# A change to a kernel

A Trainium2 kernel in Tile. Each change is traced through the code before it is run; then its result is given, and at the end why.

## The inputs

From the reference program:

~~~python
kernel_name = 'mk_decoder_preln_d4_seqx_r8_5da453'
~~~

The reference program's inputs, by name, type and shape:

~~~text
x: float32 [32, 128, 128]
ctx_1024: float32 [32, 128, 128]
mask_BxS2_ik0: int32 [32, 128]
mask_BxSxS2_fk0: float32 [32, 128, 128]
L0_attn_in_proj_w: float32 [800, 128]
L0_attn_conv_w: float32 [512, 4]
L0_attn_conv_b: float32 [512]
L0_attn_dt_bias: float32 [32]
L0_attn_A_log: float32 [32]
L0_attn_D_skip: float32 [32]
L0_attn_norm_w: float32 [256]
L0_attn_out_proj_w: float32 [128, 256]
L0_attn_ln_w: float32 [128]
L0_attn_ln_b: float32 [128]
L0_xattn_Wq1: float32 [128, 512]
L0_xattn_Wk1: float32 [128, 512]
L0_xattn_Wv1: float32 [128, 512]
L0_xattn_Wk2: float32 [128, 512]
L0_xattn_Wv2: float32 [128, 512]
L0_xattn_Wo: float32 [512, 128]
L0_xattn_bo: float32 [128]
L0_ffn_gate_w: float32 [16, 128]
L0_ffn_gate_bias: float32 [16]
L0_ffn_Wg: float32 [16, 64, 128]
L0_ffn_Wu: float32 [16, 64, 128]
L0_ffn_Wd: float32 [16, 128, 64]
L0_ffn_Ws_g: float32 [128, 128]
L0_ffn_Ws_u: float32 [128, 128]
L0_ffn_Ws_d: float32 [128, 128]
L1_attn_Wc_down: float32 [128, 64]
L1_attn_Wq_up: float32 [64, 128]
L1_attn_Wkv_up: float32 [64, 16]
L1_attn_Wc_proj: float32 [128, 128]
L1_xattn_Wq: float32 [128, 128]
L1_xattn_bq: float32 [128]
L1_xattn_Wk: float32 [128, 128]
L1_xattn_bk: float32 [128]
L1_xattn_Wv: float32 [128, 128]
L1_xattn_bv: float32 [128]
L1_xattn_Wo: float32 [128, 128]
L1_xattn_bo: float32 [128]
L1_ffn_rw1: float32 [128, 128]
L1_ffn_rb1: float32 [128]
L1_ffn_rw2: float32 [128, 8]
L1_ffn_rb2: float32 [8]
L1_ffn_ew1: float32 [8, 128, 256]
L1_ffn_eb1: float32 [8, 256]
L1_ffn_ew2: float32 [8, 256, 128]
L1_ffn_eb2: float32 [8, 128]
L2_attn_wq: float32 [128, 128]
L2_attn_bq: float32 [128]
L2_attn_wk: float32 [128, 128]
L2_attn_bk: float32 [128]
L2_attn_wv: float32 [128, 128]
L2_attn_bv: float32 [128]
L2_xattn_wq: float32 [128, 128]
L2_xattn_wk: float32 [128, 128]
L2_xattn_wv: float32 [128, 128]
L2_xattn_fc_w: float32 [128, 128]
L2_xattn_fc_b: float32 [128]
L2_xattn_rel_table: float32 [511, 16]
L2_ffn_Wr: float32 [128, 8]
L2_ffn_Wu: float32 [7, 128, 512]
L2_ffn_Wg: float32 [7, 128, 512]
L2_ffn_Wd: float32 [7, 512, 128]
L2_ffn_Wu_s: float32 [128, 512]
L2_ffn_Wg_s: float32 [128, 512]
L2_ffn_Wd_s: float32 [512, 128]
L3_attn_key_param: float32 [1, 32, 128]
L3_attn_Wq: float32 [128, 128]
L3_attn_bq: float32 [128]
L3_attn_Wk: float32 [128, 128]
L3_attn_bk: float32 [128]
L3_attn_Wv: float32 [128, 128]
L3_attn_bv: float32 [128]
L3_attn_Wo: float32 [128, 128]
L3_attn_bo: float32 [128]
L3_xattn_Wout: float32 [128, 128]
L3_xattn_bout: float32 [128]
L3_ffn_weight_q: int8 [128, 128]
L3_ffn_weight_scale: float32 [128]
L3_ffn_bias: float32 [128]
~~~

## The kernel

This version passes the check below. Parts that the changes do not touch are left out, as marked.

~~~python
from contextlib import ExitStack
import numpy as np
import concourse.bacc as bacc
import concourse.bass as bass
import concourse.tile as tile
from concourse import mybir
from concourse.bass_utils import run_bass_kernel_spmd
F32 = mybir.dt.float32
BF16 = mybir.dt.bfloat16
I32 = mybir.dt.int32
I8 = mybir.dt.int8
AF = mybir.ActivationFunctionType
ALU = mybir.AluOpType
# ... lines 14 to 19 stand in the diff
EPS = 1e-5
NEG = -(2.0**99)
class Columns:
    def __init__(self):
        self.at, self.parts, self.n = {}, [], 0
    def add(self, name, a):
        a = np.asarray(a)
        assert a.ndim == 2 and a.shape[0] <= 128, (name, a.shape)
        self.at[name] = (a.shape[0], self.n, a.shape[1])
        self.parts.append(a)
        self.n += a.shape[1]
    def array(self, rows=128):
        out = np.zeros((rows, self.n), np.float32)
        for a, (r, c, n) in zip(self.parts, self.at.values()):
            out[:r, c : c + n] = a
        return out
    def view(self, t, name, rows=None):
        r, c, n = self.at[name]
        return t[0 : rows or r, c : c + n]
def constants():
    p = np.arange(128)
    c = Columns()
# ... lines 42 to 50 stand in the diff
    for e in (4, 8, 16):
        i = np.arange(e)
        c.add(f"tri{e}", np.broadcast_to(((i[None, :] < i[:, None]) * 1.0).reshape(1, -1), (128, e * e)))
    c.add("ones", np.ones((128, 128)))
    c.add("nhalf", np.full((128, 4), -0.5))
    return c
def split(w):
    n = w.shape[0] // 128
    return w.reshape(n, 128, -1).transpose(1, 0, 2).reshape(128, -1)
def by_slot(w):
    o = np.zeros((w.shape[0], 4, 4, 4, 8), np.float32)
    for n in range(4):
        o[:, n, :, n] = w.reshape(-1, 4, 4, 8)[:, :, n]
    return o.reshape(-1, 512)
def layout(i):
    first, small, rows, wide = Columns(), Columns(), Columns(), Columns()
    w = i["L0_attn_in_proj_w"].T
    first.add("zd", np.concatenate([w[:, :256], w[:, 768:]], 1))
    first.add("xbc", w[:, 256:768])
# ... lines 70 to 98 stand in the diff
    small.add("x3_W", i["L3_xattn_Wout"].T)
    for name in ("L1_xattn_bq", "L2_attn_bq", "L2_attn_bk", "L3_attn_bq", "L3_attn_bk", "L1_ffn_rb1"):
        small.add(name, i[name][:, None])
    small.add("x1_bk", by_slot(i["L1_xattn_bk"][None])[0].reshape(4, 128).T)
    small.add("f1_eb1", split(i["L1_ffn_eb1"].reshape(-1)[:, None]))
# ... lines 104 to 106 left out
    small.add("f0_gate", i["L0_ffn_gate_w"].T)
    small.add("f0_sg", i["L0_ffn_Ws_g"].T)
    small.add("f0_su", i["L0_ffn_Ws_u"].T)
    small.add("f0_sd", i["L0_ffn_Ws_d"].T)
    units = []
# ... lines 112 to 124 left out
    for e in range(7):
        unit(i["L2_ffn_Wu"][e], i["L2_ffn_Wg"][e], split(i["L2_ffn_Wd"][e]))
    unit(i["L2_ffn_Wu_s"], i["L2_ffn_Wg_s"], split(i["L2_ffn_Wd_s"]))
    return first, small, wide, rows, np.concatenate(units, 1)
def program(ctx, tc, cols, x, ctxt, mask, drop, dfirst, dsmall, dwide, drows, dunits, dconst, drel, dwq, out):
    nc = tc.nc
    V, A, P, T, SY = nc.vector, nc.scalar, nc.gpsimd, nc.tensor, nc.sync
    cfirst, csmall, cwide, crows, cconst = cols
    const = ctx.enter_context(tc.tile_pool(name="const", bufs=1))
    units = ctx.enter_context(tc.tile_pool(name="units", bufs=5))
# ... lines 135 to 143 stand in the diff
        return big.tile(list(shape), dtype, tag="gbig", name="gbig", bufs=3)
# ... lines 145 to 155 stand in the diff
        return t.rearrange("p a b -> p (a b)")
    def bc(ap, axis, n):
        ap = ap.unsqueeze(axis)
        shape = list(ap.shape)
        shape[axis] = n
        return ap.to_broadcast(shape)
    turn = [0]
    def evac(o, p):
        turn[0] ^= 1
        if turn[0]:
            A.copy(o, p)
        else:
            V.tensor_copy(o, p)
    cs = const.tile([128, cconst.n], F32, name="cs")
    SY.dma_start(out=cs, in_=dconst)
    K = {n: cconst.view(cs, n) for n in cconst.at}
    ident = K["ident"]
    xg = []
# ... lines 174 to 178 left out
            w0 = units.tile([128, cfirst.n], F32, tag="unit", name="w0")
# ... lines 180 to 185 left out
    A.dma_start(out=ws, in_=dsmall)
    W0 = {n: cfirst.view(w0, n) for n in cfirst.at}
    WW = {n: cwide.view(ww, n, 128) for n in cwide.at}
    WR = {n: crows.view(wr, n) for n in crows.at}
    W = {n: csmall.view(ws, n) for n in csmall.at}
    U = {}
    def load_units(*which):
        for u in which:
            t = units.tile([128, UNIT], F32, tag="unit", name=f"u{u}") if u < 13 else gbig((128, UNIT))
            SY.dma_start(out=t, in_=dunits[:, u * UNIT : (u + 1) * UNIT])
            U[u] = t
    ones1 = K["ones"][0:1, :]
    ones4 = K["ones4"]
    onesb = const.tile([128, 128], BF16, name="onesb")
# ... lines 200 to 205 stand in the diff
        SY.dma_start(out=t, in_=ctxt[i * J : i * J + J].rearrange("b s d -> s b d"))
        return t
    def transposed(t, o, e=None):
        p = ps()
        for j in range(J):
# ... lines 211 to 224 stand in the diff
        xn = mid.tile([128, J, D], F32, tag="xn", name="xn", bufs=2)
        norm(xg[i], xn)
        xnT = mid.tile([128, 512], F32, tag="xnT", name="xnT", bufs=2)
        transposed(xn, xnT, A.copy)
        return xn, xnT
    def add_x(i, p):
        V.tensor_tensor(xg[i], xg[i], p, ALU.add)
    def add_out(i, oT):
        o = bmid()
        evac(o, oT)
# ... lines 235 to 238 left out
    def first_k(v, e, k):
# ... lines 240 to 244 left out
        tri = bc(K[f"tri{e}"], 1, J).rearrange("p a (i j) -> p a i j", i=e)
# ... lines 246 to 248 left out
        V.tensor_reduce(rank, gt, AX.X, ALU.add)
        V.tensor_scalar(sel, rank, k - 0.5, None, ALU.is_lt)
        return sel
    def by_expert(cw, e):
        p = ps()
        for j in range(J):
            T.transpose(p[0:e, j * 128 : (j + 1) * 128], cw[:, j, :], ident)
# ... lines 256 to 266 stand in the diff
                evac(o[:, n, :], p)
        return o
    def diagonal(v):
        ap = [list(a) for a in v.ap]
# ... lines 271 to 316 stand in the diff
            mm(p[:, j, :], yT[:, j * 128 : (j + 1) * 128], wo)
        if bo is not None:
            P.tensor_tensor(xg[i], xg[i], bc(bo, 1, J), ALU.add)
        add_x(i, p)
    def linearT(w, src, bias=None, scale=1.0):
        p = ps()
        mm(p, w, src)
        o = gmid()
        if bias is not None:
            A.activation(o, p, AF.Identity, bias=bias)
# ... lines 327 to 329 left out
    def head_values(src, w, bv):
        p = ps((128, J, 4, 4, 8))
        flat_p = p.rearrange("p j r n e -> p j (r n e)")
        for j in range(J):
            mm(flat_p[:, j], src[:, j * 128 : (j + 1) * 128], w)
        tiles = []
        for j in range(J):
            v = values_tile()
            if bv is None:
                evac(diagonal(v), p[:, j])
            else:
                V.tensor_tensor(diagonal(v), p[:, j], bv.rearrange("p (r n e) -> p r n e", r=4, n=4), ALU.add)
            tiles.append(v)
        return lambda j, r, n: flat(tiles[j][:, r, n])
    def layer0():
# ... lines 345 to 427 stand in the diff
            qT = gbig((128, 4, 512))
            kT = [gbig((128, 2, J, 256)) for _ in range(2)]
            for c in range(4):
                block = slice(c * 128, (c + 1) * 128)
                for n, src in ((0, xnT), (1, xnT), (2, ctxT[i])):
                    p = ps()
                    mm(p, ua[:, n * 512 : (n + 1) * 512][:, block], src)
                    if n == 0:
# ... lines 436 to 490 stand in the diff
        V.tensor_copy(pick, bc(ident[0:16, 0:16], 2, 64))
        for i in range(G):
            xn, xnT = layernorm(i)
            lg = ps((128, J, 16))
            for j in range(J):
                mm(lg[:, j, :], xnT[:, j * 128 : (j + 1) * 128], W["f0_gate"])
            sc, sf = small(J, 16), small(J, 16)
            A.activation(sc, lg, AF.Tanh, scale=0.5)
            V.tensor_scalar(sc, sc, 0.5, 0.5, ALU.mult, ALU.add)
            V.tensor_tensor(sf, sc, bc(WW["gate_bias"], 1, J), ALU.add)
# ... lines 501 to 508 left out
            V.tensor_tensor(s4, s4, bc(gm.rearrange("p j g -> p (j g)"), 2, 4), ALU.add)
            sel = first_k(sf, 16, 4)
            V.tensor_tensor(sel, sel, sc, ALU.mult)
            tot = small(J)
            V.tensor_reduce(tot, sel, AX.X, ALU.add)
            V.tensor_scalar(tot, tot, 1e-20, None, ALU.add)
            V.reciprocal(tot, tot)
            V.tensor_scalar(tot, tot, 2.5, None, ALU.mult)
            V.tensor_tensor(sel, sel, bc(tot, 2, 16), ALU.mult)
            cwT = by_expert(sel, 16)
# ... lines 519 to 525 stand in the diff
                A.activation(h, ph, AF.Silu)
                V.tensor_tensor(h, h, pu, ALU.mult)
                if c < 8:
                    pw = ps()
                    mm(pw, flat(pick[:, 2 * c : 2 * c + 2, :]), cwT)
                    V.tensor_tensor(h, h, pw, ALU.mult)
                mm(oT, wd[:, block] if c < 8 else W["f0_sd"], h, c == 0, c == 8)
# ... lines 533 to 569 stand in the diff
        downs += [U[7][:, e * 128 : (e + 1) * 128] for e in range(12)]
        for i in range(G):
            xn, xnT = layernorm(i)
            p = ps()
            mm(p, W["f1_rw1"], xnT)
            hT = gmid()
            A.activation(hT, p, AF.Silu, bias=W["L1_ffn_rb1"])
            lg = ps((128, J, 8))
            for j in range(J):
                mm(lg[:, j, :], hT[:, j * 128 : (j + 1) * 128], W["f1_rw2"], True, False)
# ... lines 580 to 583 left out
            V.tensor_reduce(m, l, AX.X, ALU.max)
            V.tensor_tensor(l, l, bc(m, 2, 8), ALU.subtract)
            A.activation(l, l, AF.Exp)
            V.tensor_tensor(sel, sel, l, ALU.mult)
            V.tensor_reduce(m, sel, AX.X, ALU.add)
            V.reciprocal(m, m)
            V.tensor_tensor(sel, sel, bc(m, 2, 8), ALU.mult)
            wT = by_expert(sel, 8)
            oT = acc()
# ... lines 593 to 600 stand in the diff
                    V.tensor_tensor(h, h, pw, ALU.mult)
                    mm(oT, downs[c], h, c == 0, False)
            mm(oT, W["f1_eb2"], wT, False, True)
            P.tensor_tensor(xg[i], xg[i], xn, ALU.add)
            add_out(i, oT)
    def softmax1(s, scale):
        m, rec = small(J), small(J)
        pr = bmid((128, J, 128))
        V.tensor_reduce(m, s, AX.X, ALU.max)
        V.tensor_tensor(pr, s, bc(m, 2, 128), ALU.subtract)
        A.activation(pr, pr, AF.Exp, scale=scale)
        V.tensor_reduce(rec, pr, AX.X, ALU.add)
        V.reciprocal(rec, rec)
        return pr, rec
    def layer6():
        for i in range(G):
# ... lines 617 to 624 stand in the diff
                mm(pv[:, j, :], ones1, WR["L2_attn_bv"], False, True)
                mm(s[:, j, :], qT[:, cols_j], kT[:, cols_j])
            v = gmid((128, J, 128))
            A.copy(v, pv)
            pr, rec = softmax1(s, 128**-0.5)
            prT = bmid()
            transposed(pr, prT, A.copy)
            o = ps((128, J, 128))
            for j in range(J):
                mm(o[:, j, :], prT[:, j * 128 : (j + 1) * 128], v[:, j, :])
            for j in range(J):
                V.scalar_tensor_tensor(xg[i][:, j, :], o[:, j, :], rec[:, j : j + 1], xg[i][:, j, :], ALU.mult, ALU.add)
    def layer7():
        rel = bbig((128, 16, 128))
        SY.dma_start(out=rel, in_=bass.AP(drel.tensor, 0, [[1, 128], [255, 16], [1, 128]]))
        flip = const.tile([128, 128], BF16, name="flip")
        V.tensor_copy(flip, K["flip"])
        rel12, rel3 = gbig((128, 2, 16, 128), BF16), const.tile([128, 16, 128], BF16, name="rel3")
        rels = [rel12[:, 0], rel12[:, 1], rel3]
        for n in range(3):
# ... lines 645 to 657 stand in the diff
            lg = ps((128, J, 8))
            for j in range(J):
                mm(lg[:, j, :], xnT[:, j * 128 : (j + 1) * 128], W["f2_Wr"])
            l, m = small(J, 8), small(J)
            V.tensor_reduce(m, lg, AX.X, ALU.max)
            V.tensor_tensor(l, lg, bc(m, 2, 8), ALU.subtract)
            A.activation(l, l, AF.Exp)
            V.tensor_reduce(m, l, AX.X, ALU.add)
            V.reciprocal(m, m)
            V.tensor_tensor(l, l, bc(m, 2, 8), ALU.mult)
# ... lines 668 to 671 left out
            oT = acc()
            for e in range(8):
                w = U[8 + e]
                if e < 7:
                    pw = ps()
                    mm(pw, bc(ident[0:8, e], 1, 128), wT)
                    xe = bmid()
                    V.tensor_tensor(xe, xnT, pw, ALU.mult)
                else:
# ... lines 681 to 687 stand in the diff
                    A.activation(h, ph, AF.Silu)
                    V.tensor_tensor(h, h, pu, ALU.mult)
                    mm(oT, w[:, 1024:1536][:, block], h, e == 0 and c == 0, e == 7 and c == 3)
            add_out(i, oT)
    def layer9():
        p = ps()
        mm(p[:, 0:32], W["a3_Wk"], W["a3_kp"])
        kf = const.tile([128, 32], F32, name="kf")
        A.activation(kf, p[:, 0:32], AF.Identity, bias=W["L3_attn_bk"])
        kb = const.tile([128, 16, 32], F32, name="kb")
# ... lines 698 to 706 left out
        keep = units.tile([128, 64, 32], BF16, tag="unit", name="keep")
        P.memset(keep, 1.0)
        P.memset(keep[:, :, 0:1], 0.0)
        for i in range(G):
            xn, xnT = layernorm(i)
            qT = linearT(W["a3_Wq"], xnT, W["L3_attn_bq"])
# ... lines 713 to 753 left out
            yT = gmid()
            evac(yT, yT_ps)
            by = yT.rearrange("p (n l) -> p l n", l=16)
            rows = gbig((32, 16, 16, 8))
# ... lines 758 to 765 left out
            yT = gmid((128, J, 16, 8))
# ... lines 767 to 774 left out
    def layer10():
        for i in range(G):
# ... lines 777 to 779 left out
            xn, xnT = layernorm(i)
            s = ps((128, J, 128))
            for j in range(J):
                cols_j = slice(j * 128, (j + 1) * 128)
                mm(s[:, j, :], xnT[:, cols_j], ctxT[i][:, cols_j])
            pr, rec = softmax1(s, 1.0 / 32)
            for j in range(J):
                V.scalar_tensor_tensor(pr[:, j, :], pr[:, j, :], rec[:, j : j + 1], dm[:, j, :], ALU.mult, ALU.mult)
            prT = bmid()
            transposed(pr, prT)
            o = ps()
            for j in range(J):
                cols_j = slice(j * 128, (j + 1) * 128)
                mm(o[:, cols_j], c_sb[:, j, :], prT[:, cols_j])
            yT = gmid()
            evac(yT, o)
            project(i, yT, W["x3_W"], WW["L3_xattn_bout"])
    def layer11():
# ... lines 798 to 802 left out
        for i in range(G):
            xn = mid.tile([128, J, D], F32, tag="xn", name="xn", bufs=2)
# ... lines 805 to 818 left out
            qT = gmid((128, 512), BF16)
# ... lines 820 to 835 left out
def kernel(**inputs):
    i = {k: np.asarray(v) for k, v in inputs.items()}
    first, small, wide, rows, units = layout(i)
    const = constants()
# ... lines 840 to 855 left out
    for name, a in arrays.items():
        a = np.ascontiguousarray(a)
        sent[f"in_{name}"] = a
        args.append(nc.dram_tensor(f"in_{name}", a.shape, mybir.dt.from_np(a.dtype), kind="ExternalInput").ap())
    args.append(nc.dram_tensor("out", (B, S, D), F32, kind="ExternalOutput").ap())
# ... lines 861 to 864 left out
~~~

## The check

Each version is built for the chip and then run in the instruction-level simulator with its race detector on. The run must end, and the outputs must be finite and agree with the reference within bounds. A version can fail by a data race, a semaphore race, a deadlock, NaN or inf, wrong values, a read of memory that it has not written, or a refusal by the build. The simulator fills memory that was never written with NaN and refuses most reads of bytes that still belong to an earlier tile. Tile gives a tile its slot at its first write; tiles of one tag take their slots in the order in which the code first writes them, while other ready work may be reordered; a deadlock over slots is found when the kernel is built. The race detector takes semaphore waits and drains, with what follows from them, as order. Queue order serves between TensorE's matmuls and transposes, except in the row-tile case below; on another engine it does not order a compute instruction's write after an earlier compute instruction's read, whatever the distance. It also counts as data races, when nothing orders them, two engines on one PSUM bank and 32-partition quadrant, reads included; two matmuls from different row tiles of one tiling mode into one bank and quadrant; and two Pool instructions in which different Q7 cores both read or both write the same 16 partitions, the cores being counted from each operand's start partition. A wait on an engine's compute instruction covers its earlier compute instructions. Most reads of SBUF or PSUM bytes last written under another tensor's name are refused, padding included.

## Change 1, to the kernel above

~~~diff
--- before.py
+++ after.py
@@ -14,6 +14,7 @@
 AX = mybir.AxisListType
 PSUM = bass.MemoryType.PSUM
 B, S, D = 32, 128, 128
+VALS = 6
 G = 8
 J = 4
 UNIT = 1536
@@ -42,9 +43,10 @@
     c.add("ident", np.eye(128))
     c.add("flip", np.eye(128)[::-1])
     c.add("upper", (p[:, None] <= p[None, :]) * 1.0)
-    c.add("lower", (p[None, :] < p[:, None]) * 1.0)
     c.add("causal", np.where(p[None, :] > p[:, None], NEG, 0.0))
     c.add("ones4", np.broadcast_to(np.repeat(np.eye(4), 8, 1).reshape(1, -1), (128, 128)))
+    c.add("hm8", (p[:, None] % 32 % 8 == np.arange(8)[None, :]) * (p[:, None] % 32 < 16) * 1.0)
+    c.add("acausal", np.where(p[None, :] < p[:, None], NEG, 0.0))
     c.add("hm16", (p[:, None] // 8 == np.arange(16)[None, :]) * 1.0)
     c.add("m4", (p[:, None] // 32 == np.arange(4)[None, :]) * 1.0)
     c.add("invk", np.broadcast_to(1.0 / np.arange(1, 33), (128, 32)))
@@ -70,29 +72,31 @@
     first.add("out", split(i["L0_attn_out_proj_w"].T))
     first.add("cw", split(i["L0_attn_conv_w"]))
     first.add("cb", split(i["L0_attn_conv_b"][:, None]))
-    for name in ("A_log", "D_skip", "norm_w", "ln_w", "ln_b"):
+    first.add("norm_w", split(i["L0_attn_norm_w"][:, None]))
+    first.add("D", split(np.repeat(i["L0_attn_D_skip"], 8)[:, None]))
+    for name in ("A_log", "dt_bias", "ln_w", "ln_b"):
         wide.add("m_" + name, i["L0_attn_" + name][None])
     wide.add("gate_bias", i["L0_ffn_gate_bias"][None])
     wide.add("qscale", i["L3_ffn_weight_scale"][None])
     wide.add("qbias", i["L3_ffn_bias"][None])
-    rows.add("zd", np.concatenate([np.zeros(256, np.float32), i["L0_attn_dt_bias"]])[None])
-    for name in ("L0_xattn_bo", "L1_ffn_rb2", "L2_attn_bv", "L3_attn_bv"):
+    wide.add("x0_bo", i["L0_xattn_bo"][None])
+    for name in ("L1_ffn_rb2", "L2_attn_bv", "L3_attn_bv"):
         rows.add(name, i[name][None])
     for name in ("L1_xattn_bv", "L1_xattn_bo", "L2_xattn_fc_b", "L3_attn_bo", "L3_xattn_bout"):
         wide.add(name, i[name][None])
     small.add("a1_down", i["L1_attn_Wc_down"])
     small.add("a1_q", i["L1_attn_Wq_up"])
-    small.add("a1_k", by_slot(np.tile(i["L1_attn_Wkv_up"][:, :8], (1, 16))))
+    small.add("a1_k", np.tile(i["L1_attn_Wkv_up"][:, :8], (1, 16)))
     small.add("a1_v", i["L1_attn_Wkv_up"][:, 8:])
     small.add("a1_o", i["L1_attn_Wc_proj"])
     for name in ("Wq", "Wk", "Wv", "Wo"):
         w = i["L1_xattn_" + name].T
-        small.add("x1_" + name, by_slot(w) if name == "Wk" else w)
+        small.add("x1_" + name, w)
         small.add("a3_" + name, i["L3_attn_" + name])
     for name in ("wq", "wk", "wv"):
         small.add("a2_" + name, i["L2_attn_" + name].T)
         w = i["L2_xattn_" + name].T
-        small.add("x2_" + name, by_slot(w) if name == "wk" else w)
+        small.add("x2_" + name, w)
     small.add("x2_fc", i["L2_xattn_fc_w"].T)
     small.add("f2_Wr", i["L2_ffn_Wr"])
     small.add("a3_kp", i["L3_attn_key_param"][0].T)
@@ -135,9 +139,11 @@
     big = ctx.enter_context(tc.tile_pool(name="big", bufs=1))
     mid = ctx.enter_context(tc.tile_pool(name="mid", bufs=1))
     sm = ctx.enter_context(tc.tile_pool(name="sm", bufs=4))
-    pp = ctx.enter_context(tc.tile_pool(name="pp", bufs=6, space=PSUM))
+    pp = ctx.enter_context(tc.tile_pool(name="pp", bufs=2, space=PSUM))
     def ps(shape=(128, 512), dtype=F32):
-        return pp.tile(list(shape), dtype, tag="ps", name="ps", bufs=6)
+        return pp.tile(list(shape), dtype, tag="ps", name="ps", bufs=2)
+    def two(shape=(128, 2, 512)):
+        return pp.tile(list(shape), F32, tag="two", name="two", bufs=2)
     def acc(shape=(128, 512)):
         return pp.tile(list(shape), F32, tag="acc", name="acc", bufs=2)
     def gbig(shape=(128, 2048), dtype=F32):
@@ -145,11 +151,12 @@
     def bbig(shape=(128, 2048)):
         return big.tile(list(shape), F32, tag="bbig", name="bbig", bufs=4)
     def gmid(shape=(128, 512), dtype=F32):
-        return mid.tile(list(shape), dtype, tag="gmid", name="gmid", bufs=7)
+        return mid.tile(list(shape), dtype, tag="gmid", name="gmid", bufs=10)
     def bmid(shape=(128, 512)):
         return mid.tile(list(shape), F32, tag="bmid", name="bmid", bufs=5)
     def small(*shape):
-        return sm.tile([128, *shape], F32, tag=f"s{int(np.prod(shape))}", name="s")
+        n = int(np.prod(shape))
+        return sm.tile([128, *shape], F32, tag=f"s{n}", name="s", bufs=4 if n < 64 else 2)
     def mm(o, lhsT, rhs, start=True, stop=True):
         T.matmul(o, lhsT=lhsT, rhs=rhs, start=start, stop=stop)
     def flat(t):
@@ -200,6 +207,9 @@
     V.memset(onesb, 1.0)
     identb = const.tile([128, 128], BF16, name="identb")
     V.tensor_copy(identb, ident)
+    causal, acausal = (const.tile([128, 128], BF16, name=n) for n in ("causal", "acausal"))
+    V.tensor_copy(causal, K["causal"])
+    V.tensor_copy(acausal, K["acausal"])
     ctxT = [const.tile([128, 512], F32, name=f"ctxT{i}") for i in range(G)]
     def load_ctx(i):
         t = gmid((128, J, D))
@@ -211,14 +221,20 @@
             T.transpose(p[:, j * 128 : (j + 1) * 128], t[:, j, :], ident)
         (e or evac)(o, p)
         return o
-    def norm(src, o):
+    def norm(src, o, by=None, by2=None):
         st, mv, rs = small(J, 6), small(J, 2), small(J)
         for j in range(J):
             V.bn_stats(st[:, j, :], src[:, j, :])
         for j in range(J):
             V.bn_aggr(mv[:, j, :], st[:, j, :])
-        P.tensor_scalar(rs, mv[:, :, 1], EPS, None, ALU.add)
+        if by is not None:
+            P.tensor_tensor(rs, mv[:, :, 1], by2, ALU.mult)
+            P.tensor_scalar(rs, rs, EPS, None, ALU.add)
+        else:
+            P.tensor_scalar(rs, mv[:, :, 1], EPS, None, ALU.add)
         P.tensor_tensor(rs, rs, K["nhalf"], ALU.pow)
+        if by is not None:
+            P.tensor_tensor(rs, rs, by, ALU.mult)
         for j in range(J):
             V.tensor_scalar(o[:, j, :], src[:, j, :], mv[:, j, 0:1], rs[:, j : j + 1], ALU.subtract, ALU.mult)
     def layernorm(i):
@@ -256,11 +272,18 @@
         o = gmid((e, 512))
         V.tensor_copy(o, p[0:e, :])
         return o
+    def slots(w):
+        m = w.shape[0]
+        o = gmid((128, 4, 4, 4, 8))[0:m]
+        P.memset(o, 0.0)
+        ap = [list(a) for a in o.ap]
+        V.tensor_copy(bass.AP(o.tensor, o.offset, [ap[0], [32, 4], [136, 4], [1, 8]]), w.rearrange("p (r n e) -> p r n e", r=4, n=4))
+        return o.rearrange("p n r m e -> p n (r m e)")
     def expand_keys(w, src, bias=None):
         o = gbig((128, 4, 512))
         for n in range(4):
             p = ps()
-            mm(p, w[:, n * 128 : n * 128 + 128], src)
+            mm(p, w[:, n], src)
             if bias is not None:
                 A.activation(o[:, n, :], p, AF.Identity, bias=bias[:, n : n + 1])
             else:
@@ -271,46 +294,63 @@
         assert ap[2][0] == 32 and ap[3][0] == 8, ap
         return bass.AP(v.tensor, v.offset, [ap[0], ap[1], [40, 4], [1, 8]])
     def values_tile():
-        o = mid.tile([128, 4, 4, 4, 8], F32, tag="val", name="val", bufs=5)
+        o = mid.tile([128, 4, 4, 4, 8], F32, tag="val", name="val", bufs=VALS)
         P.memset(o, 0.0)
         return o
-    def attention16(i, qT, keys, values, scale, extra, wo, bo):
-        y_ps, den_ps = acc(), acc()
-        for j in range(J):
+    def attention16(before, scale, extra, wo, bo):
+        held, probs, outs = {}, {}, {}
+        def front(n):
+            i, j = n // J, n % J
+            qT, keys, _ = held[i]
             cols_j = slice(j * 128, (j + 1) * 128)
             nm = small(16)
-            pr = bbig((128, 16, 128))
-            s = []
+            pr = probs[n] = bbig((128, 16, 128))
+            for half in range(2):
+                s = two((128, 2, 4, 128))
+                for r in (2 * half, 2 * half + 1):
+                    rows = slice(32 * r, 32 * r + 32)
+                    mm(s[:, r % 2], qT[rows, cols_j], keys[rows, :, cols_j], True, False)
+                for r in (2 * half, 2 * half + 1):
+                    for lhsT, rhs, last in extra(i, j, r):
+                        mm(s[:, r % 2], lhsT, rhs, False, last)
+                sf = s.rearrange("p r n k -> p (r n) k")
+                m = nm[:, 8 * half : 8 * half + 8]
+                part = pr[:, 8 * half : 8 * half + 8, :]
+                V.tensor_reduce(m, sf, AX.X, ALU.max)
+                V.tensor_tensor(part, sf, bc(m, 2, 128), ALU.subtract)
+                A.activation(part, part, AF.Exp, scale=scale)
+        def back(n):
+            i, j = n // J, n % J
+            values = held[i][2]
+            cols_j = slice(j * 128, (j + 1) * 128)
+            pr, prT = probs.pop(n), bbig((128, 16, 128))
             for r in range(4):
-                s.append(ps((128, 4, 128)))
-                rows = slice(32 * r, 32 * r + 32)
-                mm(s[r], qT[rows, cols_j], keys[rows, :, cols_j], True, False)
-            for r in range(4):
-                for lhsT, rhs, last in extra(j, r):
-                    mm(s[r], lhsT, rhs, False, last)
-            for r in range(4):
-                m = nm[:, 4 * r : 4 * r + 4]
-                V.tensor_reduce(m, s[r], AX.X, ALU.max)
-                V.tensor_tensor(pr[:, 4 * r : 4 * r + 4, :], s[r], bc(m, 2, 128), ALU.subtract)
-            prT = bbig((128, 16, 128))
-            for half in range(2):
-                part = pr[:, 8 * half : 8 * half + 8, :]
-                A.activation(part, part, AF.Exp, scale=scale)
-                for r in (2 * half, 2 * half + 1):
-                    t = ps((128, 4, 128))
-                    for n in range(4):
-                        T.transpose(t[:, n, :], pr[:, 4 * r + n, :], ident)
-                    A.copy(prT[:, 4 * r : 4 * r + 4, :], t)
-            for n in range(4):
-                for r in range(4):
-                    mm(y_ps[32 * r : 32 * r + 32, cols_j], values(j, r, n), prT[:, 4 * r + n, :], n == 0, n == 3)
-            for n in range(4):
-                for r in range(4):
-                    mm(den_ps[32 * r : 32 * r + 32, cols_j], ones4[:, n * 32 : n * 32 + 32], prT[:, 4 * r + n, :], n == 0, n == 3)
-        rec, yT = gmid(), gmid()
-        V.reciprocal(rec, den_ps)
-        V.tensor_tensor(yT, y_ps, rec, ALU.mult)
-        project(i, yT, wo, bo)
+                t = ps((128, 4, 128))
+                for k in range(4):
+                    T.transpose(t[:, k, :], pr[:, 4 * r + k, :], ident)
+                A.copy(prT[:, 4 * r : 4 * r + 4, :], t)
+            if j == 0:
+                outs[i] = gmid()
+            yd = acc((128, 2, 128))
+            for side in range(2):
+                for k in range(4):
+                    for r in range(4):
+                        mm(yd[32 * r : 32 * r + 32, side], ones4[:, k * 32 : k * 32 + 32] if side else values(j, r, k),
+                           prT[:, 4 * r + k, :], k == 0, k == 3)
+            rec = small(128)
+            V.reciprocal(rec, yd[:, 1])
+            V.tensor_tensor(outs[i][:, cols_j], yd[:, 0], rec, ALU.mult)
+            if j == J - 1:
+                project(i, outs.pop(i), wo, bo)
+                held.pop(i)
+        held[0] = before(0)
+        front(0)
+        for n in range(1, G * J + 1):
+            if n < G * J:
+                front(n)
+                if n % J == 3 and n // J + 1 < G:
+                    held[n // J + 1] = before(n // J + 1)
+            back(n - 1)
     def project(i, yT, wo, bo):
         p = ps((128, J, 128))
         for j in range(J):
@@ -345,83 +385,138 @@
         na = const.tile([128, 32], F32, name="na")
         A.activation(na, WW["m_A_log"], AF.Exp)
         V.tensor_scalar(na, na, -1.0, None, ALU.mult)
-        for i in range(G):
-            xn, xnT = layernorm(i)
-            zs = gbig((128, J, 256))
-            dt, dA = small(J, 32), small(J, 32)
-            for j in range(J):
-                p = ps()
-                mm(p[:, 0:288], xnT[:, j * 128 : (j + 1) * 128], W0["zd"], True, False)
-                mm(p[:, 0:288], ones1, WR["zd"], False, True)
-                A.activation(zs[:, j, :], p[:, 0:256], AF.Silu)
-                A.activation(dt[:, j, :], p[:, 256:288], AF.Tanh, scale=0.5)
-            V.tensor_scalar(dt, dt, 0.0495, 0.0505, ALU.mult, ALU.add)
-            P.tensor_tensor(dA, dt, bc(na, 1, J), ALU.mult)
-            conv = []
-            for c in range(4):
-                p = ps()
-                mm(p, W0["xbc"][:, c * 128 : (c + 1) * 128], xnT)
-                pad = mid.tile([128, J, 131], F32, tag="val", name="pad", bufs=5)
-                P.memset(pad[:, :, 0:3], 0.0)
-                A.copy(pad[:, :, 3:131], p.rearrange("p (j s) -> p j s", j=J))
-                o = gmid((128, J, 128))
-                w = W0["cw"][:, 4 * c : 4 * c + 4]
-                V.tensor_scalar(o, pad[:, :, 3:131], w[:, 3:4], W0["cb"][:, c : c + 1], ALU.mult, ALU.add)
-                for k in range(3):
-                    V.scalar_tensor_tensor(o, pad[:, :, k : k + 128], w[:, k : k + 1], o, ALU.mult, ALU.add)
-                A.activation(o, o, AF.Silu)
-                conv.append(o)
-            op = acc((128, J, 128))
-            for j in range(J):
-                p = ps((128, 256))
-                for c in range(2):
-                    T.transpose(p[:, c * 128 : (c + 1) * 128], conv[c][:, j, :], ident)
-                xh = bmid((128, 32, 8))
-                A.copy(xh.rearrange("p h e -> p (h e)"), p)
-                xdt = bmid((128, 32, 8))
-                P.tensor_tensor(xdt, xh, bc(dt[:, j, :], 2, 8), ALU.mult)
-                P.tensor_tensor(xh, xh, bc(WW["m_D_skip"], 2, 8), ALU.mult)
-                cb_ps = ps((128, 128))
-                mm(cb_ps, conv[2][:, j, :], conv[3][:, j, :])
-                cbm = small(128)
-                V.tensor_tensor(cbm, cb_ps, K["upper"], ALU.mult)
-                y_ps = ps((128, 32, 8))
+        for b in range(2):
+            block = W0["out"][:, b * 128 : b * 128 + 128]
+            V.tensor_scalar(block, block, W0["norm_w"][:, b : b + 1], None, ALU.mult)
+        kept = [gbig((128, 2, 1024)) for _ in range(3)]
+        for t in kept[0:2]:
+            P.memset(t, 0.0)
+        sides = []
+        for n in range(2):
+            t = kept[0][:, n].rearrange("p (j s r c) -> p j s r c", j=J, s=2, r=4)
+            first = bc(bc(ident[:, 0:1], 1, J), 2, 4)
+            P.tensor_copy(t[:, :, 0, :, 0:8], first.to_broadcast([128, J, 4, 8]))
+            P.tensor_copy(t[:, :, 1, :, 8:16], first.to_broadcast([128, J, 4, 8]))
+            sides.append(t)
+        xds = [kept[1][:, n].rearrange("p (a n m e) -> p a n m e", a=8, n=4, m=4) for n in range(2)]
+        rights = [kept[2][:, n].rearrange("p (a k) -> p a k", a=8) for n in range(2)]
+        norms, zs, convs, dts, fronts, sums = {}, {}, {}, {}, {}, {}
+        def before(i, c):
+            if c == 0:
+                norms[i] = layernorm(i)
+                zs[i], convs[i] = [], []
+            xnT = norms[i][1]
+            if c < 2:
+                p, z = ps(), mid.tile([128, J, 128], F32, tag="val", name="z", bufs=VALS)
+                mm(p, W0["zd"][:, c * 128 : c * 128 + 128], xnT)
+                A.activation(flat(z), p, AF.Silu)
+                zs[i].append(z)
+            if c == 2:
+                side = sides[i % 2]
+                dt, dA = small(J, 32), small(J, 32)
+                dts[i] = dt
+                p = ps((128, J, 32))
+                for j in range(J):
+                    mm(p[:, j], xnT[:, j * 128 : (j + 1) * 128], W0["zd"][:, 256:288])
+                V.tensor_tensor(dt, p, bc(WW["m_dt_bias"], 1, J), ALU.add)
+                A.activation(dt, dt, AF.Tanh, scale=0.5)
+                V.tensor_scalar(dt, dt, 0.0495, 0.0505, ALU.mult, ALU.add)
+                V.tensor_tensor(dA, dt, bc(na, 1, J), ALU.mult)
+                dA4 = dA.rearrange("p j (r n) -> p j r n", r=4)
+                V.tensor_copy(side[:, :, 1, :, 0:8], dA4)
+                V.tensor_scalar(side[:, :, 0, :, 8:16], dA4, -1.0, None, ALU.mult)
+            p = ps((128, J, 128))
+            mm(flat(p), W0["xbc"][:, c * 128 : (c + 1) * 128], xnT)
+            o = gmid((128, J, 128))
+            w = W0["cw"][:, 4 * c : 4 * c + 4]
+            A.activation(o, p, AF.Identity, bias=W0["cb"][:, c : c + 1], scale=w[:, 3:4])
+            for k in range(2, -1, -1):
+                d = 3 - k
+                V.scalar_tensor_tensor(o[:, :, d:], p[:, :, 0 : 128 - d], w[:, k : k + 1], o[:, :, d:], ALU.mult, ALU.add)
+            A.activation(o, o, AF.Silu)
+            convs[i].append(o)
+        def front(n):
+            i, j = n // J, n % J
+            conv, dt, side = convs[i], dts[i], sides[i % 2]
+            p = ps((128, 256))
+            for c in range(2):
+                T.transpose(p[:, c * 128 : (c + 1) * 128], conv[c][:, j, :], ident)
+            xd = xds[n % 2]
+            V.tensor_tensor(diagonal(xd), p.rearrange("p (a n e) -> p a n e", a=8, n=4),
+                            bc(dt[:, j, :].rearrange("p (a n) -> p a n", a=8), 3, 8), ALU.mult)
+            p = ps((128, 3, 128))
+            mm(p[:, 0], conv[2][:, j, :], conv[3][:, j, :])
+            for k in range(2):
+                mm(p[:, 1 + k], side[:, j, k].rearrange("p r c -> p (r c)"), K["upper"])
+            cbl = sm.tile([128, 2, 128], F32, tag="cbl", name="cbl", bufs=2)
+            A.copy(cbl, p[:, 0:2])
+            right = rights[n % 2]
+            V.tensor_tensor(right, bc(p[:, 2], 1, 8), bc(K["hm8"], 2, 128), ALU.mult)
+            fronts[n] = xd, cbl[:, 0], cbl[:, 1], right
+        def main(n):
+            i, j = n // J, n % J
+            xd, cb, left, right = fronts.pop(n)
+            if j == 0:
+                sums[i] = [acc((128, J, 128)) for _ in range(2)]
+            for b in range(2):
+                m = bbig((128, 2, 2, 4, 128))
                 for half in range(2):
-                    heads = slice(16 * half, 16 * half + 16)
-                    ra = bbig((128, 16, 128))
-                    P.tensor_tensor(ra, bc(dA[:, j, heads], 2, 128), bc(K["upper"], 1, 16), ALU.mult)
-                    m = bbig((128, 16, 128))
+                    seg = two((128, 2, 4, 128))
+                    for r2 in range(2):
+                        r = 2 * b + r2
+                        rows = slice(32 * r, 32 * r + 16)
+                        mm(seg[:, r2], left[rows, :], right[rows, 4 * half : 4 * half + 4], True, False)
+                    for r2 in range(2):
+                        mm(seg[:, r2], identb, bc(acausal, 1, 4), False, True)
+                    A.activation(m[:, :, half], seg, AF.Exp)
+                mf = m.rearrange("p r h k q -> p (r h) k q")
+                V.tensor_tensor(mf, mf, bc(bc(cb, 1, 4), 1, 4), ALU.mult)
+                for k in range(4):
                     for r in range(4):
-                        seg = ps((128, 4, 128))
-                        mm(seg, K["lower"], ra[:, 4 * r : 4 * r + 4, :])
-                        A.activation(m[:, 4 * r : 4 * r + 4, :], seg, AF.Exp)
-                    V.tensor_tensor(m, m, bc(cbm, 1, 16), ALU.mult)
-                    for h in range(16):
-                        mm(y_ps[:, 16 * half + h, :], m[:, h, :], xdt[:, 16 * half + h, :])
-                y = bmid((128, 256))
-                V.tensor_tensor(y, flat(y_ps), flat(xh), ALU.add)
-                V.tensor_tensor(y, y, zs[:, j, :], ALU.mult)
-                ms, sq = small(1), bmid((128, 256))
-                A.activation(sq, y, AF.Square, accum_out=ms)
-                P.tensor_scalar(ms, ms, 1.0 / 256, 1e-5, ALU.mult, ALU.add)
-                P.tensor_tensor(ms, ms, K["nhalf"][:, 0:1], ALU.pow)
-                V.scalar_tensor_tensor(y, y, ms, WW["m_norm_w"], ALU.mult, ALU.mult)
-                t = ps((128, 2, 128))
-                for c in range(2):
-                    T.transpose(t[:, c, :], y[:, c * 128 : (c + 1) * 128], ident)
-                yT = bmid((128, 2, 128))
-                A.copy(yT, t)
-                for c in range(2):
-                    mm(op[:, j, :], yT[:, c, :], W0["out"][:, c * 128 : (c + 1) * 128], c == 0, c == 1)
+                        mm(sums[i][b][32 * r : 32 * r + 32, j], flat(xd[:, 4 * b + r, k]), mf[:, r, k], k == 0, k == 3)
+        def after(i):
+            xn = norms.pop(i)[0]
+            ys, sq = [], []
+            for b in range(2):
+                y = bmid((128, J, 128))
+                V.scalar_tensor_tensor(y, convs[i][b], W0["D"][:, b : b + 1], sums[i][b], ALU.mult, ALU.add)
+                V.tensor_tensor(y, y, zs[i][b], ALU.mult)
+                q = bmid((128, J, 128))
+                A.activation(q, y, AF.Square)
+                ys.append(y)
+                sq.append(q)
+            msp, op = ps((128, J)), ps((128, J, 128))
+            for j in range(J):
+                for b in range(2):
+                    mm(op[:, j], ys[b][:, j], W0["out"][:, b * 128 : b * 128 + 128], b == 0, b == 1)
+            for j in range(J):
+                for b in range(2):
+                    mm(msp[:, j : j + 1], sq[b][:, j], K["ones"][:, 0:1], b == 0, b == 1)
+            rs, r2 = small(J), small(J)
+            V.tensor_scalar(rs, msp, 1.0 / 256, 1e-5, ALU.mult, ALU.add)
+            V.reciprocal(r2, rs)
+            P.tensor_tensor(rs, rs, K["nhalf"], ALU.pow)
             ln = bmid((128, J, 128))
-            norm(op, ln)
+            norm(op, ln, rs, r2)
             P.tensor_tensor(ln, ln, bc(WW["m_ln_w"], 1, J), ALU.mult)
             P.tensor_tensor(ln, ln, bc(WW["m_ln_b"], 1, J), ALU.add)
             P.tensor_tensor(xn, xn, ln, ALU.add)
             P.tensor_tensor(xg[i], xg[i], xn, ALU.add)
+        for c in range(4):
+            before(0, c)
+        front(0)
+        for n in range(G * J):
+            if n // J + 1 < G:
+                before(n // J + 1, n % J)
+            if n + 1 < G * J:
+                front(n + 1)
+            main(n)
+            if n % J == J - 1:
+                after(n // J)
     def layer1():
         ua, ub = U[0], U[1]
-        for i in range(G):
+        held, probs, outs = {}, {}, {}
+        def before(i):
             c_sb = load_ctx(i)
             transposed(c_sb, ctxT[i])
             xn, xnT = layernorm(i)
@@ -436,55 +531,75 @@
                         evac(qT[:, c, :], p)
                     else:
                         evac(kT[c // 2][:, c % 2, :, (n - 1) * 128 : n * 128], p.rearrange("p (j k) -> p j k", j=J))
-            op = acc((128, J, 128))
-            for j in range(J):
-                cols_j = slice(j * 128, (j + 1) * 128)
-                v = [mid.tile([128, 8, 65], F32, tag="val", name="v", bufs=5) for _ in range(2)]
-                for n, src in ((0, xnT), (1, ctxT[i])):
-                    p = ps()
-                    mm(p, src[:, cols_j], ub[:, n * 512 : (n + 1) * 512])
-                    P.memset(v[n][:, :, 64:65], 1.0)
-                    evac(v[n][:, :, 0:64], p.rearrange("p (h e) -> p h e", h=8))
-                nm = small(8)
-                pr = bbig((128, 8, 256))
-                for bank in range(4):
-                    s = ps((128, 2, 256))
-                    heads = [4 * (bank // 2) + bank % 2 + 2 * n for n in range(2)]
-                    for n, h in enumerate(heads):
-                        rows = slice(64 * (h % 2), 64 * (h % 2) + 64)
-                        c = h // 2
-                        mm(s[:, n, :], qT[rows, c, cols_j], kT[c // 2][rows, c % 2, j, :])
-                    m = nm[:, 2 * bank : 2 * bank + 2]
-                    V.tensor_reduce(m, s, AX.X, ALU.max)
-                    V.tensor_scalar(m, m, -0.125, None, ALU.mult)
-                    for n, h in enumerate(heads):
-                        A.activation(pr[:, h, :], s[:, n, :], AF.Exp, bias=m[:, n : n + 1], scale=0.125)
-                prT = bbig((128, 8, 2, 128))
-                for r in range(4):
-                    t = ps((128, 2, 2, 128))
-                    for n in range(4):
-                        T.transpose(t[:, n // 2, n % 2, :], pr[:, 2 * r + n // 2, (n % 2) * 128 : (n % 2) * 128 + 128], ident)
-                    V.tensor_copy(prT[:, 2 * r : 2 * r + 2], t)
-                o = bmid((128, 8, 64))
+            P.tensor_tensor(xg[i], xg[i], bc(WW["x0_bo"], 1, J), ALU.add)
+            held[i] = xnT, qT, kT
+        def front(n):
+            i, j = n // J, n % J
+            _, qT, kT = held[i]
+            cols_j = slice(j * 128, (j + 1) * 128)
+            nm, den = small(8), small(8)
+            pr = bbig((128, 8, 256))
+            for c2 in range(2):
+                s = two((128, 2, 2, 256))
+                for c in (2 * c2, 2 * c2 + 1):
+                    for half in range(2):
+                        rows = slice(64 * half, 64 * half + 64)
+                        mm(s[:, half, c % 2], qT[rows, c, cols_j], kT[c // 2][rows, c % 2, j, :])
+                m = nm[:, 4 * c2 : 4 * c2 + 4]
+                V.tensor_reduce(m, s.rearrange("p h c k -> p (h c) k"), AX.X, ALU.max)
+                V.tensor_scalar(m, m, -0.125, None, ALU.mult)
                 for half in range(2):
-                    po = ps((128, 4, 65))
-                    for n in range(4):
-                        h = 4 * half + n
-                        for kb in range(2):
-                            mm(po[:, n, :], prT[:, h, kb, :], v[kb][:, h, :], kb == 0, kb == 1)
-                    rec = small(4, 1)
-                    V.reciprocal(rec, po[:, :, 64:65])
-                    V.tensor_tensor(o[:, 4 * half : 4 * half + 4, :], po[:, :, 0:64], rec.to_broadcast([128, 4, 64]), ALU.mult)
-                t = ps((128, 4, 128))
-                of = flat(o)
-                for c in range(4):
-                    T.transpose(t[:, c, :], of[:, c * 128 : (c + 1) * 128], ident)
-                oT = bmid((128, 4, 128))
-                evac(oT, t)
-                for c in range(4):
-                    mm(op[:, j, :], oT[:, c, :], ub[:, 1024 + c * 128 : 1152 + c * 128], c == 0, False)
-                mm(op[:, j, :], ones1, WR["L0_xattn_bo"], False, True)
-            add_x(i, op)
+                    for k in range(2):
+                        h = 4 * c2 + 2 * k + half
+                        A.activation(pr[:, h, :], s[:, half, k, :], AF.Exp, bias=m[:, 2 * half + k : 2 * half + k + 1], scale=0.125,
+                                     accum_out=den[:, h : h + 1])
+            rec, wide_rec = small(8), bmid((128, 8, 64))
+            V.reciprocal(rec, den)
+            P.tensor_copy(wide_rec, bc(rec, 2, 64))
+            probs[n] = pr, wide_rec
+        def back(n):
+            i, j = n // J, n % J
+            xnT = held[i][0]
+            cols_j = slice(j * 128, (j + 1) * 128)
+            pr, wide_rec = probs.pop(n)
+            v = [mid.tile([128, 512], F32, tag="val", name="v", bufs=VALS) for _ in range(2)]
+            for k, src in ((0, xnT), (1, ctxT[i])):
+                p = ps()
+                mm(p, src[:, cols_j], ub[:, k * 512 : (k + 1) * 512])
+                evac(v[k], p)
+            prT = bbig((128, 8, 2, 128))
+            for r in range(4):
+                t = ps((128, 2, 2, 128))
+                for k in range(4):
+                    T.transpose(t[:, k // 2, k % 2, :], pr[:, 2 * r + k // 2, (k % 2) * 128 : (k % 2) * 128 + 128], ident)
+                V.tensor_copy(prT[:, 2 * r : 2 * r + 2], t)
+            pb = ps((128, 4, 128))
+            for c in range(4):
+                mm(pb[:, c], wide_rec[:, 2 * c : 2 * c + 2].rearrange("p h e -> p (h e)"), ident)
+            rb = bmid((128, 4, 128))
+            A.copy(rb, pb)
+            if j == 0:
+                outs[i] = acc((128, J, 128))
+            po = acc((128, 4, 128))
+            for c in range(4):
+                for kb in range(2):
+                    for half in range(2):
+                        h = 2 * c + half
+                        mm(po[64 * half : 64 * half + 64, c], v[kb][:, h * 64 : h * 64 + 64], prT[:, h, kb, :], kb == 0, kb == 1)
+            oT = bmid((128, 4, 128))
+            V.tensor_tensor(oT, po, rb, ALU.mult)
+            for c in range(4):
+                mm(outs[i][:, j, :], oT[:, c, :], ub[:, 1024 + c * 128 : 1152 + c * 128], c == 0, c == 3)
+            if j == J - 1:
+                add_x(i, outs.pop(i))
+        before(0)
+        front(0)
+        for n in range(1, G * J + 1):
+            if n < G * J:
+                if n % J == 0:
+                    before(n // J)
+                front(n)
+            back(n - 1)
     def layer2():
         wg, wu, wd = U[2], U[3], U[4]
         pick = gbig((16, 16, 64))
@@ -519,7 +634,8 @@
             oT = acc()
             for c in range(9):
                 block = slice(c * 128, (c + 1) * 128)
-                ph, pu = ps(), ps()
+                pa = two()
+                ph, pu = pa[:, 0], pa[:, 1]
                 mm(ph, wg[:, block] if c < 8 else W["f0_sg"], xnT)
                 mm(pu, wu[:, block] if c < 8 else W["f0_su"], xnT)
                 h = bmid()
@@ -533,37 +649,38 @@
             P.tensor_tensor(xg[i], xg[i], xn, ALU.add)
             add_out(i, oT)
     def layer3():
-        cm = const.tile([128, 4, 128], BF16, name="cm")
-        V.tensor_copy(cm, bc(K["causal"], 1, 4))
-        for i in range(G):
+        wk = slots(W["a1_k"])
+        def before(i):
             xn, xnT = layernorm(i)
             p = ps()
             mm(p[0:64, :], W["a1_down"], xnT)
             lat = gmid((64, 512))
             A.copy(lat, p[0:64, :])
             qT = linearT(W["a1_q"], lat)
-            keys = expand_keys(W["a1_k"], lat)
+            keys = expand_keys(wk, lat)
             v = values_tile()
             pv = ps((128, J, 8))
             for j in range(J):
                 mm(pv[:, j, :], lat[:, j * 128 : (j + 1) * 128], W["a1_v"])
-            vd = diagonal(v)
-            V.tensor_copy(vd[:, 0:J], bc(pv, 2, 4))
-            attention16(i, qT, keys, lambda j, r, n: flat(v[:, j, n]), 8**-0.5, lambda j, r: ((identb, cm, True),), W["a1_o"], None)
+            V.tensor_copy(diagonal(v)[:, 0:J], bc(pv, 2, 4))
+            return qT, keys, lambda j, r, n: flat(v[:, j, n])
+        attention16(before, 8**-0.5, lambda i, j, r: ((identb, bc(causal, 1, 4), True),), W["a1_o"], None)
     def layer4():
-        for i in range(G):
+        masks = {}
+        wk = slots(W["x1_Wk"])
+        def before(i):
             mi = gmid((128, J * S), I32)
             SY.dma_start(out=mi, in_=mask[i * J : i * J + J].rearrange("b s -> (b s)").unsqueeze(0).to_broadcast([128, J * S]))
-            mb = gmid((128, J * S), BF16)
+            mb = masks[i] = gmid((128, J * S), BF16)
             V.tensor_scalar(mb, mi, 0.0, -1e20, ALU.is_equal, ALU.mult)
             xn, xnT = layernorm(i)
             qT = linearT(W["x1_Wq"], xnT, W["L1_xattn_bq"])
-            keys = expand_keys(W["x1_Wk"], ctxT[i], W["x1_bk"])
-            v = head_values(ctxT[i], W["x1_Wv"], WW["L1_xattn_bv"])
-            def extra(j, r):
-                row = slice(32 * r, 32 * r + 1)
-                return ((onesb[row, :], bc(mb[row, j * S : (j + 1) * S], 1, 4), True),)
-            attention16(i, qT, keys, v, 8**-0.5, extra, W["x1_Wo"], WW["L1_xattn_bo"])
+            keys = expand_keys(wk, ctxT[i], W["x1_bk"])
+            return qT, keys, head_values(ctxT[i], W["x1_Wv"], WW["L1_xattn_bv"])
+        def extra(i, j, r):
+            row = slice(32 * r, 32 * r + 1)
+            return ((onesb[row, :], bc(masks[i][row, j * S : (j + 1) * S], 1, 4), True),)
+        attention16(before, 8**-0.5, extra, W["x1_Wo"], WW["L1_xattn_bo"])
     def layer5():
         ups = [U[5][:, e * 128 : (e + 1) * 128] for e in range(8)] + [U[6][:, e * 128 : (e + 1) * 128] for e in range(8)]
         downs = [U[6][:, 1024 + e * 128 : 1152 + e * 128] for e in range(4)]
@@ -593,8 +710,9 @@
             for e in range(8):
                 pw = ps()
                 mm(pw, bc(ident[0:8, e], 1, 128), wT)
+                pa = two()
                 for c in range(2 * e, 2 * e + 2):
-                    ph = ps()
+                    ph = pa[:, c % 2]
                     mm(ph, ups[c], xnT)
                     h = bmid()
                     A.activation(h, ph, AF.Silu, bias=W["f1_eb1"][:, c : c + 1])
@@ -617,8 +735,8 @@
             xn, xnT = layernorm(i)
             qT = linearT(W["a2_wq"], xnT, W["L2_attn_bq"])
             kT = linearT(W["a2_wk"], xnT, W["L2_attn_bk"])
-            pv = ps((128, J, 128))
-            s = ps((128, J, 128))
+            pa = two((128, 2, J, 128))
+            pv, s = pa[:, 0], pa[:, 1]
             for j in range(J):
                 cols_j = slice(j * 128, (j + 1) * 128)
                 mm(pv[:, j, :], xnT[:, cols_j], W["a2_wv"], True, False)
@@ -645,13 +763,14 @@
             V.tensor_copy(rels[n], rel)
             if n < 2:
                 V.tensor_tensor(rel, rel, rels[n], ALU.subtract)
-        for i in range(G):
+        wk = slots(W["x2_wk"])
+        def before(i):
             xn, xnT = layernorm(i)
             qT = linearT(W["x2_wq"], xnT, scale=8**-0.5)
-            keys = expand_keys(W["x2_wk"], ctxT[i])
-            v = head_values(ctxT[i], W["x2_wv"], None)
-            attention16(i, qT, keys, v, 1.0, lambda j, r: [(flip, rels[n][:, 4 * r : 4 * r + 4, :], n == 2) for n in range(3)],
-                        W["x2_fc"], WW["L2_xattn_fc_b"])
+            keys = expand_keys(wk, ctxT[i])
+            return qT, keys, head_values(ctxT[i], W["x2_wv"], None)
+        attention16(before, 1.0, lambda i, j, r: [(flip, rels[n][:, 4 * r : 4 * r + 4, :], n == 2) for n in range(3)],
+                    W["x2_fc"], WW["L2_xattn_fc_b"])
     def layer8():
         for i in range(G):
             xn, xnT = layernorm(i)
@@ -681,7 +800,8 @@
                     xe = xnT
                 for c in range(4):
                     block = slice(c * 128, (c + 1) * 128)
-                    pu, ph = ps(), ps()
+                    pa = two()
+                    pu, ph = pa[:, 0], pa[:, 1]
                     mm(pu, w[:, 0:512][:, block], xe)
                     mm(ph, w[:, 512:1024][:, block], xnT)
                     h = bmid()
~~~

### Trace

1. The hunks, in order.
- `VALS = 6` is added. Constant `lower` goes; `hm8` and `acausal` come.
- `layout`: norm_w and D become per-partition columns of `first`; dt_bias and x0_bo move to `wide`; three `by_slot` weights become plain 128-column ones.
- PSUM: `ps` drops from 6 slots to 2; tag `two` is new (2 slots of 2 banks); `acc` stays 2.
- SBUF: `gmid` 7 to 10. `small` becomes `bufs=4 if n < 64 else 2`, for every caller.
- `causal` and `acausal` are bf16 constants; `norm` gets `by, by2`; `slots` is new.
- `attention16` is pipelined into front and back; layer0 and layer1 likewise, with new algebra.
- layers 2, 5, 6, 8 use `two`; layers 3, 4, 7 use the new attention.

2. PSUM space. `ps` 2 banks, `two` 2 x 2 = 4, `acc` 2: exactly 8 banks of 2 KiB. No room is missing.

3. Row tiles in one bank. In attention, `mm(s[:, r % 2], qT[rows, cols_j], ...)` puts r=0 in bank 0 and r=1 in bank 1 of the first `two`, r=2 and r=3 in the second. layer1 writes `s[:, half, c % 2]`, where one half is 512 fp32, one bank, and rows 64*half stay with it. layer0's `seg[:, r2]` has one r per bank. Within one tile, no two small row tiles share a bank. The mask matmul in layers 0, 3 and 7 uses the whole array, not another row tile of the same mode.

4. Accumulation groups. The Trainium skill's PSUM page says that a first matmul clears the bits of its bank over the quadrants written. For `yd`, side 0 finishes k=0..3 on all four quadrants before side 1 starts. `po` closes kb=1 for c before c+1 starts. `sums[i][b]` closes k=3 for each j. No open group is cleared.

5. layer0 algebra. Column 32r+c of `side[:, j, 0]` is 1 for c<8 and -dA for 8..15; slot 1 holds dA and then 1. Times `upper` these give left = (1, -cum) and right = (cum, 1), with `hm8` selecting rows n and 8+n. Then seg[s,q] = cum(q) - cum(s), and `acausal` adds NEG where q<s. The head in seg is 8(2b+r2)+4half+k; in xd it is 4(4b+2r2+half)+k. These are equal. `norm` computes (var/(ms+eps)+EPS)^-0.5 times (ms+eps)^-0.5, with norm_w folded into `W0["out"]`. The values agree.

6. Unwritten bytes? `kept[0]` and `kept[1]` are memset whole. `rights` is written whole by the `V.tensor_tensor(right, ...)` before the matmul. Rows 16..31 of each quadrant are zero. `slots` memsets `o` before the diagonal copy, whose steps 32 and 136 match shape (4,4,4,8). All reads are covered.

7. Slots of `val` and `acc`. In layer4 at n=3, `before(1)` follows back(0) and back(1) (the latter at n=2), while values 2 and 3 of image 0 are held: 2+4=6, equal to VALS. In layer1 `po` is first written before `outs[i]`; at n=4 the old po is released and then the old outs by `add_x`. Both fit.

8. `gmid` and `bbig`. layer0 holds at most 8 conv tiles of 10. Attention holds pr(n), pr(n-1) and prT(n-1): 3 of 4. `gbig` in layer0 is 3 of 3 and in layer1 qT plus two kT, whose readers are all fronts already issued. In layer7 rel12 plus two keys makes 3.

9. `small` with two slots, layer0: dt and dA are both `small(J, 32)`, n=128, 2 slots. At n=2, `before(1, 2)` writes dt(1) into dA(0)'s slot. dA(1) then needs dt(0)'s slot, which front(3), issued later in the code, still reads. Is that a cycle? front(3) reads convs[0], dts[0] and sides[0], none of them from dA(1), and it first-writes no tile of tag s128. Its `ps` tiles come after the ps tiles of before(1, 2), and those are released without dA(1). It can be scheduled ahead, so this closes.

10. `small` with two slots, layer2. `sc, sf = small(J, 16), small(J, 16)` has n=64, and 64 < 64 is false, so tag s64 now has 2 slots where it had the pool's 4. Who else needs them? `sel = first_k(sf, 16, 4)` is followed by `V.tensor_tensor(sel, sel, sc, ALU.mult)`, so sc is held through first_k. Inside stand `V.tensor_reduce(rank, gt, AX.X, ALU.add)` and `V.tensor_scalar(sel, rank, k - 0.5, None, ALU.is_lt)`. rank and sel are two [128, J, 16] tiles, distinct by name.

11. First trip, i=0, if rank and sel are `small(J, e)`: sc takes slot 0, sf slot 1. sf's last reads build gt, so slot 1 frees and rank takes it. Then sel needs a slot at its first write. Slot 0 is sc, whose last reader is the multiply that itself reads sel. Slot 1 is rank, whose only reader is the very instruction that writes sel. Neither can free: three tiles are live in two slots. Reordering gives no way out, because each release depends on sel's first write. The allocation lines of first_k are left out, so the tag of rank and sel is not shown. The printed uses show small statistics, and sc, sf, rank, sel make exactly the former 4 slots.

12. Remaining places. layer5's `by_expert` and first_k with e=8 are n=32, still 4 slots. layer2's `pa` with `pw` fits. In layer0's `after`, op and msp use both ps slots, and msp is released by `V.tensor_scalar(rs, msp, ...)` before norm needs it. `rec = small(128)` in attention is one tile per back. layers 9 and 11 are mostly left out, so their count of live `ps` tiles cannot be checked against 2.

13. Weighing. Arithmetic, PSUM banks, row tiles and coverage hold. The fault that stands is the s64 count in layer2: sc, rank and sel live together with two slots, a slot cycle found at build time on every schedule. It rests on hidden allocation lines in first_k, which leaves some chance of a pass. The unseen `ps` users of layers 9 and 11 would fail the same way. The forecast is a deadlock over slots.

Verdict before the run: it deadlocks (chance of passing: 32 in 100).

### Result

The version deadlocked.

~~~text
DeadlockException: Deadlock detected!
Tile s_7931 (needed by I-7937, InstBNStatsAggregate from kernel.py::229) is waiting for a slot of tag 's8' of pool 'sm' (bufs=4); all of that tag's slots are held by s_7235, s_7409, s_7583, s_7757.
Tile val_10640 (needed by I-10641, InstMemset from kernel.py::298) is waiting for a slot of tag 'val' (without tag= or offset=, a tile's tag is its name) of pool 'mid' (bufs=6); all of that tag's slots are held by val_10263, val_8506, val_8755, val_9132, val_9509, val_9886.
Tile u7_7055 (needed by I-7056, InstDMACopy from kernel.py::202) is waiting for a slot of tag 'unit' of pool 'units' (bufs=5); all of that tag's slots are held by u2_119, u3_121, u4_123, u5_3507, u6_7053.
Tile s_7119 (needed by I-7121, InstTensorScalarPtr from kernel.py::266) is waiting for a slot of tag 's64' of pool 'sm' (bufs=2); all of that tag's slots are held by s_7089, s_7118.
Tile bmid_7190 (needed by I-7191, InstActivation from kernel.py::642) is waiting for a slot of tag 'bmid' (without tag= or offset=, a tile's tag is its name) of pool 'mid' (bufs=5); all of that tag's slots are held by bmid_7140, bmid_7150, bmid_7160, bmid_7170, bmid_7180.
Tile two_7207 (needed by I-7208, InstMatmult from kernel.py::161) is waiting for a slot of tag 'two' (without tag= or offset=, a tile's tag is its name) of pool 'pp' (bufs=2); all of that tag's slots are held by two_7187, two_7197.
If the tiles on a line above must be live at the same time, raise bufs= for their tag or give some of them another tag.
  line 981, in kernel: with tile.TileContext(nc) as tc, ExitStack() as ctx:
~~~

## Trying a fix

Steps 10 and 11 found it: s_7119, written at line 266, waits on tag s64 (bufs=2), held by s_7089 and s_7118, which are sc and most likely rank. The line in `small` must give n = 64 its former four slots.

~~~diff
--- before.py
+++ after.py
@@ -157,5 +157,5 @@
     def small(*shape):
         n = int(np.prod(shape))
-        return sm.tile([128, *shape], F32, tag=f"s{n}", name="s", bufs=4 if n < 64 else 2)
+        return sm.tile([128, *shape], F32, tag=f"s{n}", name="s", bufs=4 if n <= 64 else 2)
     def mm(o, lhsT, rhs, start=True, stop=True):
         T.matmul(o, lhsT=lhsT, rhs=rhs, start=start, stop=stop)
~~~

With four slots sel finds a free one beside sc, sf and rank, so the multiply can run and release sc. The other waits in the message follow layer2's stall. The cost is two more tiles of 256 bytes per partition, 512 bytes in all, against an SBUF total that the printed lines do not settle. The unseen PSUM users of layers 9 and 11 may hide another slot shortage under `ps` with two slots. Chance of passing: 85 in 100.

The patched version passed the check.

The run confirms the cause: with four slots for n = 64 the build orders every instruction and the check passes, though not on a chip. The patch cures the fault for the check. It gives up the cut of `s64`, 512 bytes per partition; the cut for larger shapes stays. It does not show that four is the least count, nor whose tile s_7118 is: "most likely rank" guesses at left-out lines of `first_k`.

## Why change 1 failed

A tile keeps its slot until its last reader or writer has finished, so a tag needs at least as many slots as tiles that must be live at once. The rule comes from the check, which finds such a cycle when the kernel is built. Before the change, the pool's `bufs=4` covered this tag.

On a chip. The build stops while the instructions are being ordered, so no program exists and nothing reaches a chip.

The trace in hindsight. The forecast was right. Steps 10 and 11 decided it. The allocation lines of `first_k` are left out, so the tag was a guess there; the message confirms it.

Step 5, "is 1 for c<8": false. The column is `ident[:, 0:1]`, 1 on partition 0 only; that is why its product with `upper` gives 1 everywhere. Its conclusion stands.

Step 12, "`by_expert` and first_k with e=8 are n=32": `by_expert` takes `ps()` and `gmid((e, 512))`, no `small` tile. Step 12, "before norm needs it": `norm` takes no `ps` tile and does not read `msp`; that the two slots suffice in `after` still holds.

The patched version passes with the rest unchanged, which settles for the check step 9's two-slot `dt` and `dA` and step 12's doubt over `ps` in layers 9 and 11.

To carry over. When a change cuts a tag's slots by a size threshold, work out which tags lose slots, a shape exactly on the threshold included, and count the tiles of each such tag that must be live at once, including those a called helper holds.
